# A change to a kernel

A Trainium2 kernel in Tile for eight cores. Each change is traced through the code before it is run; then its result is given, and at the end why.

## The inputs

From the reference program:

~~~python
kernel_name = 'mk_conv_preact_d2_conv_nchw384_e232f1'
def setup_float32(seed: int = 0):
    np.random.seed(seed)
    _w = jnp.asarray
    def _rec_inputs():
        import jax
        import jax.numpy as jnp
        _gk = jax.random.key(0)
        x = -0.0001538 + 1 * jax.random.normal(jax.random.fold_in(_gk, 1), (16, 384, 32, 32), jnp.float32)
        return x
    x = _rec_inputs()
    def _L0_conv_setup():
        import jax, jax.numpy as jnp
        import numpy as np
        B, C, H, W = (16, 384, 32, 32)
        NUM_HEADS = 8
        HEAD_DIM = C // NUM_HEADS
        SCALE = HEAD_DIM ** (-0.5)
        key = jax.random.key(0)
        k0, k1, k2, k3 = jax.random.split(key, 4)
        s = 0.02
        return {'x': jax.random.normal(k0, (B, C, H, W), dtype=jnp.float32), 'w_qkv': jax.random.normal(k1, (3 * C, C), dtype=jnp.float32) * s, 'w_proj': jax.random.normal(k2, (C, C), dtype=jnp.float32) * s, 'b_proj': jax.random.normal(k3, (C,), dtype=jnp.float32) * s}
    _L0_conv_all = _L0_conv_setup()
    _L0_conv_in = {k: v for k, v in _L0_conv_all.items() if k in ('w_qkv', 'w_proj', 'b_proj', )}
    del _L0_conv_all
    def _L1_conv_setup():
        import jax, jax.numpy as jnp
        import numpy as np
        STRIDE = 1
        PAD = 3
        def _dwconv(x, w, stride, pad):
            C = x.shape[1]
            return jax.lax.conv_general_dilated(x, w, window_strides=(stride, stride), padding=[(pad, pad), (pad, pad)], dimension_numbers=('NCHW', 'OIHW', 'NCHW'), feature_group_count=C)
        key = jax.random.key(0)
        k1, k2 = jax.random.split(key)
        x = jax.random.normal(k1, (16, 384, 64, 64), dtype=jnp.float32)
        k_sz = 7
        fan_out = 1 * k_sz * k_sz
        std = np.sqrt(2.0 / fan_out).astype(np.float32)
        weight = jax.random.normal(k2, (384, 1, k_sz, k_sz), dtype=jnp.float32) * std
        return {'x': x, 'weight': weight}
    _L1_conv_all = _L1_conv_setup()
    _L1_conv_in = {k: v for k, v in _L1_conv_all.items() if k in ('weight', )}
    del _L1_conv_all
    return {
        "x": x,
        "L0_conv_w_qkv": _L0_conv_in["w_qkv"],
        "L0_conv_w_proj": _L0_conv_in["w_proj"],
        "L0_conv_b_proj": _L0_conv_in["b_proj"],
        "L1_conv_weight": _L1_conv_in["weight"],
    }
def setup_inputs():
    return {k: jnp.asarray(v).astype(jnp.bfloat16) for k, v in setup_float32(0).items()}
~~~

## The kernel

This version passes the check below.

~~~python
import concourse.bass as bass
import concourse.tile as tile
from concourse import mybir
from concourse.masks import make_identity
from concourse.replica_groups import get_cc_xor_peer_info
BF = mybir.dt.bfloat16
I32 = mybir.dt.int32
F32 = mybir.dt.float32
ALU = mybir.AluOpType
AF = mybir.ActivationFunctionType
AX = mybir.AxisListType
POOL = mybir.EngineType.Pool
SP = mybir.EngineType.SP
PSUM = bass.MemoryType.PSUM
DRAM = bass.MemoryType.DRAM
C, N, D, NH = 384, 1024, 48, 8
G = [list(range(8))]
SCALE = D ** -0.5
EPS = 1e-5
LO, HI = 1e-30, 1e30
HP = 4000
NOSYNC = mybir.DependencyInfo(mybir.DependencyClass.NoSync, mybir.DependencyReason.DATA)
PEE, ACTE, DVEE = mybir.EngineType.PE, mybir.EngineType.Activation, mybir.EngineType.DVE
def input_shard_spec():
    return {
        "x": (("core_a", "core_b", "hbm"), None, None, None),
        "L1_conv_weight": (("core_a", "core_b", "hbm"), None, None, None),
    }
def bc(ap, shape):
    return ap.broadcast_to(shape)
def kernel(tc, ins, outs):
    nc = tc.nc
    V, S, T, P = nc.vector, nc.scalar, nc.tensor, nc.gpsimd
    x, wqkv, wproj = ins["x"], ins["L0_conv_w_qkv"], ins["L0_conv_w_proj"]
    bproj, wconv = ins["L0_conv_b_proj"], ins["L1_conv_weight"]
    out = outs[0]
    from contextlib import ExitStack
    with ExitStack() as es:
        cst = es.enter_context(tc.tile_pool(name="cst", bufs=1))
        wk = es.enter_context(tc.tile_pool(name="wk", bufs=2))
        ps = es.enter_context(tc.tile_pool(name="ps", bufs=2, space=PSUM))
        dr = es.enter_context(tc.tile_pool(name="dr", bufs=1, space=DRAM))
        S.preload_act_table_set("natural_log_exp_and_others")
        xr = []
        for i in range(2):
            t = cst.tile([128, 3, N], BF, name=f"xr{i}")
            xr.append(t)
        xv = [x[i].rearrange("(t p) h w -> p t (h w)", p=128) for i in range(2)]
        for t in range(3):
            nc.sync.dma_start(out=xr[0][:, t], in_=xv[0][:, t])
        wraw = wk.tile([128, 9, C], BF, tag="gt", name="wraw")
        nc.scalar.dma_start(out=wraw[:], in_=wqkv[:, :].rearrange("(t p) c -> p t c", p=128))
        wpraw = wk.tile([128, 3, C], BF, tag="send", bufs=1, name="wpraw")
        nc.scalar.dma_start(out=wpraw[:], in_=wproj[:, :].rearrange("(t p) c -> p t c", p=128))
        nc.sync.dma_start(out=xr[1][:], in_=xv[1])
        biasb = cst.tile([128, C], BF, name="biasb")
        nc.scalar.dma_start(out=biasb[:], in_=bproj[:].partition_broadcast(128))
        cw = cst.tile([48, 49], BF, name="cw")
        nc.scalar.dma_start(out=cw[:], in_=wconv[:, :, :, :].rearrange("c o h w -> c (o h w)"))
        ident = cst.tile([128, 128], BF, name="ident")
        make_identity(nc, ident[:])
        ones1 = cst.tile([128, 1], BF, name="ones1")
        V.memset(ones1[:], 1.0)
        Gm = cst.tile([128, 3, C], F32, name="Gm")
        P.memset(Gm[:], 1.0)
        for t in range(3):
            g3 = Gm[:, t].rearrange("p (g j) -> p g j", j=12)
            P.affine_select(out=g3, in_=g3, pattern=[[-12, 32], [0, 12]], compare_op=ALU.is_ge,
                            fill=0.0, base=128 * t, channel_multiplier=1)
            P.affine_select(out=g3, in_=g3, pattern=[[12, 32], [0, 12]], compare_op=ALU.is_ge,
                            fill=0.0, base=11 - 128 * t, channel_multiplier=-1)
        S4 = cst.tile([48, 4], F32, name="S4")
        P.memset(S4[:], 1.0 / (12 * N))
        P.affine_select(out=S4[:], in_=S4[:], pattern=[[-12, 4]], compare_op=ALU.is_ge,
                        fill=0.0, base=0, channel_multiplier=1)
        P.affine_select(out=S4[:], in_=S4[:], pattern=[[12, 4]], compare_op=ALU.is_ge,
                        fill=0.0, base=11, channel_multiplier=-1)
        ones48 = cst.tile([48, 128], F32, name="ones48")
        V.memset(ones48[:], 1.0)
        onesf = cst.tile([128, 1], F32, name="onesf")
        V.memset(onesf[:], 1.0)
        mhalf = cst.tile([128, 1], F32, name="mhalf")
        V.memset(mhalf[:], -0.5)
        bank = ps.tile([128, 512], F32, tag="bank", bufs=1, name="bank")
        T.matmul(bank[:, 0:128], ident[:], ident[:], start=True, stop=True, skip_group_check=True)
        WqT = cst.tile([128, 3, 4, 128], BF, name="WqT")
        WkT = cst.tile([128, 3, 4, 128], BF, name="WkT")
        WvT = cst.tile([128, 3, C], BF, name="WvT")
        WpT = cst.tile([128, 3, C], BF, name="WpT")
        V.memset(WqT[:], 0.0)
        V.memset(WkT[:], 0.0)
        def wtr(q3):
            for k in range(3):
                pt = ps.tile([128, 3, 128], BF, tag="mm", name="pt")
                for j in range(3):
                    src = wraw[:, q3 * 3 + j] if q3 < 3 else wpraw[:, j]
                    T.transpose(pt[:, j], src[:, 128 * k:128 * k + 128], ident[:])
                flat = pt[:].rearrange("p a b -> p (a b)")
                if q3 < 2:
                    dst = (WqT, WkT)[q3][:, k].rearrange("p a (h z) -> p (a h) z", z=64)[:, :, 0:48]
                    S.copy(dst, flat.rearrange("p (h d) -> p h d", d=48))
                else:
                    S.copy((WvT if q3 == 2 else WpT)[:, k], flat)
        xh = []
        def gn1(i):
            st = wk.tile([128, 3, 2, 6], F32, tag="bnst", name="st")
            mv = wk.tile([128, 3, 2], F32, tag="bnmv", name="mv")
            for t in range(3):
                for h in range(2):
                    V.bn_stats(st[:, t, h], xr[i][:, t, 512 * h:512 * h + 512])
                V.bn_aggr(mv[:, t], st[:, t])
            e2 = wk.tile([128, 3, 2], F32, tag="bne2", name="e2")
            V.tensor_tensor(e2[:, :, 1], mv[:, :, 0], mv[:, :, 0], ALU.mult)
            V.tensor_tensor(e2[:, :, 1], e2[:, :, 1], mv[:, :, 1], ALU.add)
            V.tensor_copy(e2[:, :, 0], mv[:, :, 0])
            pg = ps.tile([128, 3, 2], F32, tag="mm", name="pg")
            for t2 in range(3):
                srcs = [t for t in range(3) if abs(t - t2) <= 1]
                for n_, t in enumerate(srcs):
                    T.matmul(pg[:, t2], Gm[:, t, 128 * t2:128 * t2 + 128], e2[:, t],
                             start=(n_ == 0), stop=(n_ == len(srcs) - 1))
            gs = wk.tile([128, 3, 2], F32, tag="gs", name="gs")
            V.tensor_scalar(gs[:], pg[:], 1.0 / 12, None, ALU.mult)
            ab = wk.tile([128, 2, 3], F32, tag="ab", name="ab")
            V.tensor_tensor(ab[:, 0], gs[:, :, 0], gs[:, :, 0], ALU.mult)
            V.tensor_tensor(ab[:, 0], gs[:, :, 1], ab[:, 0], ALU.subtract)
            rsqrt(ab[:, 0], ab[:, 0], i == 1)
            V.tensor_tensor(ab[:, 1], gs[:, :, 0], ab[:, 0], ALU.mult)
            V.tensor_scalar(ab[:, 1], ab[:, 1], -1.0, None, ALU.mult)
            xt = wk.tile([128, 3, N], BF, tag="xh", bufs=1, name="xt")
            for t in range(3):
                if i == 0 and t == 1:
                    S.activation(xt[:, t], xr[i][:, t], AF.Identity, bias=ab[:, 1, t:t + 1], scale=ab[:, 0, t:t + 1])
                    continue
                V.tensor_scalar(xt[:, t], xr[i][:, t], ab[:, 0, t:t + 1], ab[:, 1, t:t + 1], ALU.mult, ALU.add)
            return xt
        def rsqrt(o, v, pool=False):
            V.tensor_scalar(o, v, 0.0, EPS, ALU.max, ALU.add)
            if pool:
                P.tensor_tensor(o, o, bc(mhalf[:], [128, o.shape[1]]), ALU.pow)
                return
            S.activation(o, o, AF.Ln)
            S.activation(o, o, AF.Exp, scale=-0.5)
        W49 = cst.tile([48, 4, 49], F32, name="W49")
        Wpad = wk.tile([48, 64, 15], BF, tag="pe", bufs=4, name="Wpad")
        V.memset(Wpad[:], 0.0)
        def rot(dst, src):
            d3 = W49[:, dst].rearrange("c (a b) -> c a b", b=7)
            s3 = src.rearrange("c (a b) -> c a b", b=7)
            for i in range(7):
                P.tensor_copy(d3[:, i, :], s3[:, :, 6 - i])
        Tz = cst.tile([128, 48, 12, 32], BF, name="Tz")
        def toeplitz():
            P.tensor_copy(W49[:, 0], cw[:])
            rot(1, W49[:, 0])
            P.tensor_tensor(W49[:, 0], W49[:, 0], W49[:, 1], ALU.add)
            rot(1, W49[:, 0])
            rot(2, W49[:, 1])
            P.tensor_tensor(W49[:, 0], W49[:, 0], W49[:, 2], ALU.add)
            P.tensor_scalar(Wpad[:, 28:35, 4:11].rearrange("c x y -> c y x"),
                            W49[:, 0].rearrange("c (y x) -> c y x", x=7), 0.25, 0.0, ALU.mult, ALU.add)
            wd = dr.tile([48, 64 * 15], BF, name="wd")
            nc.sync.dma_start(out=wd[:], in_=Wpad[:].rearrange("c x y -> c (x y)"))
            we = dr.tile([32, 48, 484], BF, name="we")
            wdap = wd[:]
            nc.sync.dma_start(out=we[:].rearrange("x c u -> c x u"),
                              in_=bass.AP(wdap.tensor, wdap.offset + 31 * 15, [[960, 48], [-15, 32], [1, 484]]))
            CH = 16
            for c0 in range(0, 48, CH):
                stg = wk.tile([128, CH, 480], BF, tag="gt", name="stg")
                for yi in range(4):
                    nc.sync.dma_start(out=stg[32 * yi:32 * yi + 32], in_=we[:, c0:c0 + CH, 3 - yi:483 - yi])
                for cc in range(CH):
                    P.tensor_copy(Tz[:, c0 + cc], stg[:, cc].rearrange("p (x u) -> p u x", u=15)[:, 0:12, :])
        qT = {}
        kT = {}
        Vt = [None]
        Ot = {}
        def qk_proj(i, xt, p):
            for nm, W, lst in (("q", WqT, qT), ("k", WkT, kT)):
                dst = wk.tile([128, N], BF, tag=f"{nm}{p}", bufs=2, name=f"{nm}T")
                for h in range(2):
                    pp = ps.tile([128, 512], F32, tag="mm", name="pp")
                    for k in range(3):
                        T.matmul(pp[:], W[:, k, p], xt[:, k, 512 * h:512 * h + 512], start=(k == 0), stop=(k == 2))
                    if i == 0 and p == 0 and nm == "q":
                        S.copy(dst[:, 512 * h:512 * h + 512], pp[:])
                    else:
                        V.tensor_copy(dst[:, 512 * h:512 * h + 512], pp[:])
                lst[i, p] = dst
        def v_proj(i, xt):
            vt = wk.tile([128, 8, 8, 49], BF, tag="vt", name="vt")
            P.memset(vt[:, :, :, 48:49], 1.0)
            for m in range(8):
                pp = ps.tile([128, 512], F32, tag="mm", name="pp")
                for k in range(3):
                    T.matmul(pp[:, 0:C], xt[:, k, 128 * m:128 * m + 128], WvT[:, k], start=(k == 0), stop=(k == 2))
                V.tensor_copy(vt[:, m, :, 0:48], pp[:, 0:C].rearrange("p (h d) -> p h d", d=48))
            return vt
        def attn(i, nh, p, vt, O, rall):
            av = ps.tile([128, 4, 2, 49], F32, tag="av", bufs=1, name="av")
            for m in range(8):
                sp = ps.tile([128, 2, 512], F32, tag="s", name="sp")
                for a in range(2):
                    T.matmul(sp[:, a], kT[i, p][64 * a:64 * a + 48, 128 * m:128 * m + 128],
                             qT[i, p][64 * a:64 * a + 48, 512 * nh:512 * nh + 512], start=True, stop=True)
                pe = wk.tile([128, 2, 512], BF, tag="pe", bufs=4, name="pe")
                S.activation(pe[:], sp[:], AF.Exp, scale=SCALE)
                for a in range(2):
                    for n_ in range(4):
                        lm = T.matmul(av[:, n_, a], pe[:, a, 128 * n_:128 * n_ + 128], vt[:, m, 2 * p + a],
                                 start=(m == 0 and a == 0 and n_ == 0), stop=(m == 7), skip_group_check=True)
            rc = rall[:, nh, p]
            av8 = av[:].rearrange("p n a d -> p (n a) d")
            V.reciprocal(rc, av8[:, :, 48])
            V.tensor_tensor(O[:, :, 96 * p:96 * p + 96].rearrange("p n (a d) -> p n a d", d=48),
                            av[:, :, :, 0:48],
                            bc(rc.rearrange("p (n a) -> p n a", a=2).unsqueeze(3), [128, 4, 2, 48]), ALU.mult)
            return lm
        def flags(halves, rall, col):
            h0, hn = halves[0], len(halves)
            ok = wk.tile([128, 64], F32, tag="ok", name="ok")
            r2 = rall[:, h0:h0 + hn].rearrange("p h a b -> p (h a b)")
            V.tensor_scalar(ok[:, 0:32 * hn], r2, LO, None, ALU.is_ge)
            V.scalar_tensor_tensor(ok[:, 0:32 * hn], r2, HI, ok[:, 0:32 * hn], ALU.is_le, ALU.mult)
            os_ = wk.tile([128, 1], F32, tag="os_", name="os_")
            V.reduce_sum(os_[:], ok[:, 0:32 * hn], axis=AX.X)
            pf = bank[0:1, col:col + 1]
            T.matmul(pf, os_[:], onesf[:], start=False, stop=True, skip_group_check=True)
            of = wk.tile([1, 2], F32, tag="of", name="of")
            V.tensor_copy(of[:, 0:1], pf)
            return of
        def guard(i, halves, vt, Os, of, after):
            hn = len(halves)
            oi = wk.tile([1, 1], I32, tag="oi", name="oi")
            if after is None:
                V.tensor_copy(oi[:], of[:, 0:1])
            else:
                V.tensor_scalar(of[:, 1:2], after, 0.0, None, ALU.is_ge)
                V.tensor_tensor(oi[:], of[:, 0:1], of[:, 1:2], ALU.max)
            cnt = nc.values_load(oi[0:1, 0:1], engines=[PEE, ACTE, DVEE], min_val=0, max_val=4096 * hn)
            with tc.If(cnt < 4096 * hn, preferred_fallthrough_block=False):
                for nh in halves:
                    for n_ in range(4):
                        for h in range(8):
                            p, a = h // 2, h % 2
                            n0 = 512 * nh + 128 * n_
                            sp = ps.tile([128, 2, 512], F32, tag="s", name="sp")
                            for hf in range(2):
                                T.matmul(sp[:, hf], qT[i, p][64 * a:64 * a + 48, n0:n0 + 128],
                                         kT[i, p][64 * a:64 * a + 48, 512 * hf:512 * hf + 512], start=True, stop=True)
                            mx = wk.tile([128, 2], F32, tag="mx", name="mx")
                            V.reduce_max(mx[:, 0:1], sp[:].rearrange("p a b -> p (a b)"), axis=AX.X)
                            V.tensor_scalar(mx[:, 1:2], mx[:, 0:1], -SCALE, None, ALU.mult)
                            pe = wk.tile([128, 2, 512], BF, tag="pe", bufs=4, name="pe")
                            S.activation(pe[:], sp[:], AF.Exp, scale=SCALE, bias=mx[:, 1:2])
                            pt = ps.tile([128, 8, 128], BF, tag="mm", name="pt")
                            pf2 = pe[:].rearrange("p a b -> p (a b)")
                            for m in range(8):
                                T.transpose(pt[:, m], pf2[:, 128 * m:128 * m + 128], ident[:])
                            pT = wk.tile([128, 8, 128], BF, tag="pe", bufs=4, name="pT")
                            V.tensor_copy(pT[:], pt[:])
                            av = ps.tile([128, 4, 2, 49], F32, tag="av", bufs=1, name="av")
                            for m in range(8):
                                T.matmul(av[:, 0, 0], pT[:, m], vt[:, m, h], start=(m == 0), stop=(m == 7))
                            V.reciprocal(mx[:, 0:1], av[:, 0, 0, 48:49])
                            V.tensor_scalar(Os[nh][:, n_, 48 * h:48 * h + 48], av[:, 0, 0, 0:48], mx[:, 0:1], None, ALU.mult)
        def post(i, nh, O, send, stps, tiles):
            for n_ in tiles:
                nt = 4 * nh + n_
                pt = ps.tile([128, 3, 128], BF, tag="mm", name="pt")
                for k in range(3):
                    T.transpose(pt[:, k], O[:, n_, 128 * k:128 * k + 128], ident[:])
                ot = wk.tile([128, 3, 128], BF, tag="ot", name="ot")
                V.tensor_copy(ot[:], pt[:])
                pp = ps.tile([128, 512], F32, tag="mm", name="pp")
                for k in range(3):
                    T.matmul(pp[:, 0:C], ot[:, k], WpT[:, k], start=(k == 0), stop=False, skip_group_check=True)
                for k in range(3):
                    T.matmul(pp[:, 128 * k:128 * k + 128], xr[i][:, k, 128 * nt:128 * nt + 128], ident[:],
                             start=False, stop=(k == 2), skip_group_check=True)
                V.tensor_tensor(send[:, :, 0, nt], pp[:, 0:C].rearrange("p (r c) -> p r c", c=48),
                                biasb[:].rearrange("p (r c) -> p r c", c=48), ALU.add)
                y = send[:, :, 0, nt]
                y2 = wk.tile([128, C], BF, tag="y2", name="y2")
                if i == 1 and nh == 1:
                    S.activation(y2[:].rearrange("p (r c) -> p r c", c=48), y, AF.Square)
                else:
                    (V if i else P).tensor_tensor(y2[:].rearrange("p (r c) -> p r c", c=48), y, y, ALU.mult)
                for k in range(8):
                    T.matmul(stps[0:48, k:k + 1], send[:, k, 0, nt], ones1[:],
                             start=False, stop=(nt == 7), skip_group_check=True)
                    T.matmul(stps[0:48, 8 + k:9 + k], y2[:, 48 * k:48 * k + 48], ones1[:],
                             start=False, stop=(nt == 7), skip_group_check=True)
        def post_tail(O, send, stps):
            ots, ys = [], []
            for n_ in range(4):
                pt = ps.tile([128, 3, 128], BF, tag="mm", name="pt")
                for k in range(3):
                    T.transpose(pt[:, k], O[:, n_, 128 * k:128 * k + 128], ident[:])
                ot = wk.tile([128, 3, 128], BF, tag="ott", bufs=4, name="ot")
                (S.copy if n_ % 2 else V.tensor_copy)(ot[:], pt[:])
                ots.append(ot)
            for j in range(2):
                pp = ps.tile([128, 2, 512], F32, tag="s", name="pp")
                for n_ in range(2):
                    nt = 4 + 2 * j + n_
                    for k in range(3):
                        T.matmul(pp[:, n_, 128 * k:128 * k + 128], xr[1][:, k, 128 * nt:128 * nt + 128], ident[:],
                                 start=(k == 0), stop=False, skip_group_check=True)
                    for k in range(3):
                        T.matmul(pp[:, n_, 0:C], ots[2 * j + n_][:, k], WpT[:, k], start=False, stop=(k == 2),
                                 skip_group_check=True)
                    V.tensor_tensor(send[:, :, 0, nt], pp[:, n_, 0:C].rearrange("p (r c) -> p r c", c=48),
                                    biasb[:].rearrange("p (r c) -> p r c", c=48), ALU.add)
                    y2 = wk.tile([128, C], BF, tag="ott", bufs=4, name="y2")
                    S.activation(y2[:].rearrange("p (r c) -> p r c", c=48), send[:, :, 0, nt], AF.Square)
                    ys.append(y2)
            for n_ in range(4):
                for k in range(8):
                    T.matmul(stps[0:48, k:k + 1], send[:, k, 0, 4 + n_], ones1[:],
                             start=False, stop=(n_ == 3), skip_group_check=True)
                for k in range(8):
                    T.matmul(stps[0:48, 8 + k:9 + k], ys[n_][:, 48 * k:48 * k + 48], ones1[:],
                             start=False, stop=(n_ == 3), skip_group_check=True)
        def finish(i, send, stps):
            sc = wk.tile([48, 2, 8, 4], F32, tag="sc", name="sc")
            V.tensor_tensor(sc[:], bc(stps[0:48, 0:16].rearrange("p (s r) -> p s r", s=2).unsqueeze(3), [48, 2, 8, 4]),
                            bc(S4[:].unsqueeze(1).unsqueeze(1), [48, 2, 8, 4]), ALU.mult)
            pg = ps.tile([128, 2, 32], F32, tag="mm", name="pg")
            T.matmul(pg[:].rearrange("p a b -> p (a b)"), ones48[:], sc[:].rearrange("p s r g -> p (s r g)"),
                     start=True, stop=True)
            m_ = wk.tile([128, 2, 32], F32, tag="m_", name="m_")
            V.tensor_copy(m_[:], pg[:])
            r_ = wk.tile([128, 32], F32, tag="r_", name="r_")
            V.tensor_tensor(r_[:], m_[:, 0], m_[:, 0], ALU.mult)
            V.tensor_tensor(r_[:], m_[:, 1], r_[:], ALU.subtract)
            rsqrt(r_[:], r_[:], i == 0)
            for r in range(8):
                yv = send[:, r, 0].rearrange("p b (g j) -> p b g j", j=12)
                zv = send[:, r, 1].rearrange("p b (g j) -> p b g j", j=12)
                mb = bc(m_[:, 0, 4 * r:4 * r + 4].unsqueeze(1).unsqueeze(3), [128, 8, 4, 12])
                rb = bc(r_[:, 4 * r:4 * r + 4].unsqueeze(1).unsqueeze(3), [128, 8, 4, 12])
                tmp = wk.tile([128, 8, 4, 12], BF, tag="ztmp", bufs=3, name="ztmp")
                E = P if r in (2, 5, 7) else V
                E.tensor_tensor(tmp[:], yv, mb, ALU.subtract)
                E.tensor_tensor(zv, tmp[:], rb, ALU.mult)
            rcv = wk.tile([128, 8, 2, 8, 48], BF, tag="rcv", bufs=1, name="rcv")
            with tc.collective(replica_groups=G, shared_outs=[rcv[:]], sems=1) as cc:
                (rv,) = cc.sems
                inc = cc.remote_dma_broadcast_einops(
                    rcv[:].rearrange("p r a b c -> p r (a b c)"), send[:].rearrange("p r a b c -> p r (a b c)"),
                    remote_sem=rv, rearrange="R p S f -> S p R f")
                cc.wait_inc(rv, inc, acquire=[rcv[:]])
            return rcv
        def new_gt():
            return wk.tile([128, 8, N], BF, tag="gt", bufs=2, name="gt")
        def conv(i, rcv, gt, g, after=None):
            z = rcv[:, :, 1]
            if True:
                o1 = wk.tile([128, 8, 8, 16], BF, tag="o1", name="o1")
                for hf in range(2):
                    pp = ps.tile([128, 8, 8, 8], F32, tag="mm", name="pc")
                    for c8 in range(8):
                        c = 16 * g + 8 * hf + c8
                        for n_, dl in enumerate((0, 1, -1)):
                            lo, hi = max(0, -dl), 8 - max(0, dl)
                            u = 4 - 4 * dl
                            mmi = T.matmul(pp[:, c8, :, lo:hi], Tz[:, c, u:u + 4, :].rearrange("p a b -> p (a b)"),
                                     z[:, :, lo + dl:hi + dl, c], start=(n_ == 0), stop=(n_ == 2),
                                     skip_group_check=True)
                            if after is not None:
                                tc.add_manual_dep(mmi.ins, after.ins.name, NOSYNC, reason="conv behind this unit")
                                after = None
                    V.tensor_tensor(o1[:, :, :, 8 * hf:8 * hf + 8],
                                    pp[:].rearrange("p c i b -> p b i c"),
                                    rcv[:, :, 0, :, 16 * g + 8 * hf:16 * g + 8 * hf + 8].rearrange("p i b c -> p b i c"),
                                    ALU.add)
                pt = ps.tile([128, 8, 128], BF, tag="mm", name="pt")
                for b in range(8):
                    T.transpose(pt[:, b], o1[:, b].rearrange("p i c -> p (i c)"), ident[:])
                (S.copy if i else V.tensor_copy)(gt[:, 0], pt[:].rearrange("p b n -> p (b n)"))
        def peer(arm, r):
            k = (arm.logical % 8) ^ r
            return get_cc_xor_peer_info(arm.logical, k, node_id_4=arm.node_id_4)
        def gsend(cc, rv, gt, first):
            for arm in tc.SwitchCoreId([POOL], n=256):
                me = arm.logical % 8
                if me:
                    p = peer(arm, 0)
                    cc.remote_dma(gt[:, me], gt[:, 0], remote_sem=rv, pid=p.peer_pid,
                                  routing_id=p.peer_routing_id, dma_engine_mask=p.peer_dma_mask)
                else:
                    if first:
                        cc.wait_entry_barrier(synchronizes=first)
                    tot = 0
                    for q in range(1, 8):
                        pi = get_cc_xor_peer_info(arm.logical ^ q, q, node_id_4=arm.node_id_4)
                        tot += bin(pi.peer_dma_mask).count("1")
                    cc.wait_inc(rv, tot, acquire=[gt[:, 1:8]])
        def store(i, gt, g):
            for arm in tc.SwitchCoreId([SP], n=256):
                if arm.logical % 8:
                    continue
                for r in range(8):
                    c0 = 48 * r + 16 * g
                    ov = out[:, :, :, :].rearrange("(m i) c h w -> i m c (h w)", i=2)[i, :, c0:c0 + 16]
                    nc.sync.dma_start(out=ov, in_=gt[:, r])
        def gather2(i, rcv, befores):
            gt = [new_gt(), new_gt()]
            conv(i, rcv, gt[0], 0, befores[0])
            with tc.collective(replica_groups=G, shared_outs=[gt[0][:, 1:8], gt[1][:, 1:8]], sems=2,
                               alternate_barrier_sems=True) as cc:
                gsend(cc, cc.sems[0], gt[0], [gt[0][:, 1:8], gt[1][:, 1:8]])
                store(i, gt[0], 0)
                conv(i, rcv, gt[1], 1, befores[1])
                gsend(cc, cc.sems[1], gt[1], None)
            store(i, gt[1], 1)
        def gather1(i, rcv, before):
            gt = new_gt()
            conv(i, rcv, gt, 2, before)
            with tc.collective(replica_groups=G, shared_outs=[gt[:, 1:8]], sems=1, alternate_barrier_sems=True) as cc:
                gsend(cc, cc.sems[0], gt, [gt[:, 1:8]])
            store(i, gt, 2)
        def new_img(i):
            return dict(stps=bank[:, 128 + 16 * i:144 + 16 * i],
                        send=wk.tile([128, 8, 2, 8, 48], BF, tag="send", bufs=1, name="send"))
        def new_O():
            return wk.tile([128, 4, C], BF, tag="O", bufs=3, name="O")
        def new_r():
            return wk.tile([128, 2, 4, 8], F32, tag="rall", name="rall")
        xt0 = None
        wtr(0)
        wtr(1)
        xt0 = gn1(0)
        qk_proj(0, xt0, 0)
        wtr(2)
        vt0 = v_proj(0, xt0)
        toeplitz()
        wtr(3)
        O0, r0 = [new_O(), None], new_r()
        xt1 = None
        for u in range(8):
            nh, p = u // 4, u % 4
            if u == 4:
                O0[1] = new_O()
            with tc.high_priority(offset=HP):
                attn(0, nh, p, vt0, O0[nh], r0)
            if u < 3:
                qk_proj(0, xt0, u + 1)
            if u == 3:
                xt1 = gn1(1)
                qk_proj(1, xt1, 0)
            if u == 4:
                vt1 = v_proj(1, xt1)
            if 5 <= u:
                qk_proj(1, xt1, u - 4)
        i0 = new_img(0)
        O1, r1 = [None, None], new_r()
        st = {}
        with tc.high_priority(offset=HP):
            f0 = flags([0, 1], r0, 200)
        def bg(u):
            if u == 0:
                guard(0, [0, 1], vt0, O0, f0, r1[0:1, 0, 0, 0:1])
                post(0, 0, O0[0], i0["send"], i0["stps"], range(4))
            elif u == 1:
                post(0, 1, O0[1], i0["send"], i0["stps"], range(4))
                st["rcv"] = finish(0, i0["send"], i0["stps"])
            if u == 3:
                with tc.high_priority(offset=HP):
                    st["f1"] = flags([0], r1, 201)
            if u == 4:
                guard(1, [0], vt1, O1, st["f1"], r1[0:1, 1, 0, 0:1])
            if u == 5:
                gather2(0, st["rcv"], [last[4], last[5]])
            if u == 6:
                st["i1"] = new_img(1)
                post(1, 0, O1[0], st["i1"]["send"], st["i1"]["stps"], range(4))
            if u == 7:
                gather1(0, st["rcv"], last[6])
        last = {}
        for u in range(8):
            nh, p = u // 4, u % 4
            if p == 0:
                O1[nh] = new_O()
            with tc.high_priority(offset=HP):
                last[u] = attn(1, nh, p, vt1, O1[nh], r1)
            bg(u)
        i1 = st["i1"]
        guard(1, [1], vt1, O1, flags([1], r1, 202), None)
        post_tail(O1[1], i1["send"], i1["stps"])
        rcv = finish(1, i1["send"], i1["stps"])
        gather2(1, rcv, [None, None])
        gather1(1, rcv, None)
~~~

## The check

Each version is built for the chip and then run in the instruction-level simulator with its race detector on. The run must end, and the outputs must be finite and agree with the reference within bounds. A version can fail by a data race, a semaphore race, a deadlock, NaN or inf, wrong values, a read of memory that it has not written, or a refusal by the build. The simulator fills memory that was never written with NaN and refuses most reads of bytes that still belong to an earlier tile. Tile gives a tile its slot at its first write; tiles of one tag take their slots in the order in which the code first writes them, while other ready work may be reordered; a deadlock over slots is found when the kernel is built.

## Change 1, to the kernel above

~~~diff
--- before.py
+++ after.py
@@ -19,6 +19,7 @@
 EPS = 1e-5
 LO, HI = 1e-30, 1e30
 HP = 4000
+PAY = 784
 NOSYNC = mybir.DependencyInfo(mybir.DependencyClass.NoSync, mybir.DependencyReason.DATA)
 PEE, ACTE, DVEE = mybir.EngineType.PE, mybir.EngineType.Activation, mybir.EngineType.DVE
 def input_shard_spec():
@@ -217,54 +218,40 @@
                             av[:, :, :, 0:48],
                             bc(rc.rearrange("p (n a) -> p n a", a=2).unsqueeze(3), [128, 4, 2, 48]), ALU.mult)
             return lm
-        def flags(halves, rall, col):
-            h0, hn = halves[0], len(halves)
+        def flags(rall, send):
             ok = wk.tile([128, 64], F32, tag="ok", name="ok")
-            r2 = rall[:, h0:h0 + hn].rearrange("p h a b -> p (h a b)")
-            V.tensor_scalar(ok[:, 0:32 * hn], r2, LO, None, ALU.is_ge)
-            V.scalar_tensor_tensor(ok[:, 0:32 * hn], r2, HI, ok[:, 0:32 * hn], ALU.is_le, ALU.mult)
+            r2 = rall[:].rearrange("p h a b -> p (h a b)")
+            V.tensor_scalar(ok[:], r2, LO, None, ALU.is_ge)
+            V.scalar_tensor_tensor(ok[:], r2, HI, ok[:], ALU.is_le, ALU.mult)
             os_ = wk.tile([128, 1], F32, tag="os_", name="os_")
-            V.reduce_sum(os_[:], ok[:, 0:32 * hn], axis=AX.X)
-            pf = bank[0:1, col:col + 1]
-            T.matmul(pf, os_[:], onesf[:], start=False, stop=True, skip_group_check=True)
-            of = wk.tile([1, 2], F32, tag="of", name="of")
-            V.tensor_copy(of[:, 0:1], pf)
-            return of
-        def guard(i, halves, vt, Os, of, after):
-            hn = len(halves)
-            oi = wk.tile([1, 1], I32, tag="oi", name="oi")
-            if after is None:
-                V.tensor_copy(oi[:], of[:, 0:1])
-            else:
-                V.tensor_scalar(of[:, 1:2], after, 0.0, None, ALU.is_ge)
-                V.tensor_tensor(oi[:], of[:, 0:1], of[:, 1:2], ALU.max)
-            cnt = nc.values_load(oi[0:1, 0:1], engines=[PEE, ACTE, DVEE], min_val=0, max_val=4096 * hn)
-            with tc.If(cnt < 4096 * hn, preferred_fallthrough_block=False):
-                for nh in halves:
-                    for n_ in range(4):
-                        for h in range(8):
-                            p, a = h // 2, h % 2
-                            n0 = 512 * nh + 128 * n_
-                            sp = ps.tile([128, 2, 512], F32, tag="s", name="sp")
-                            for hf in range(2):
-                                T.matmul(sp[:, hf], qT[i, p][64 * a:64 * a + 48, n0:n0 + 128],
-                                         kT[i, p][64 * a:64 * a + 48, 512 * hf:512 * hf + 512], start=True, stop=True)
-                            mx = wk.tile([128, 2], F32, tag="mx", name="mx")
-                            V.reduce_max(mx[:, 0:1], sp[:].rearrange("p a b -> p (a b)"), axis=AX.X)
-                            V.tensor_scalar(mx[:, 1:2], mx[:, 0:1], -SCALE, None, ALU.mult)
-                            pe = wk.tile([128, 2, 512], BF, tag="pe", bufs=4, name="pe")
-                            S.activation(pe[:], sp[:], AF.Exp, scale=SCALE, bias=mx[:, 1:2])
-                            pt = ps.tile([128, 8, 128], BF, tag="mm", name="pt")
-                            pf2 = pe[:].rearrange("p a b -> p (a b)")
-                            for m in range(8):
-                                T.transpose(pt[:, m], pf2[:, 128 * m:128 * m + 128], ident[:])
-                            pT = wk.tile([128, 8, 128], BF, tag="pe", bufs=4, name="pT")
-                            V.tensor_copy(pT[:], pt[:])
-                            av = ps.tile([128, 4, 2, 49], F32, tag="av", bufs=1, name="av")
-                            for m in range(8):
-                                T.matmul(av[:, 0, 0], pT[:, m], vt[:, m, h], start=(m == 0), stop=(m == 7))
-                            V.reciprocal(mx[:, 0:1], av[:, 0, 0, 48:49])
-                            V.tensor_scalar(Os[nh][:, n_, 48 * h:48 * h + 48], av[:, 0, 0, 0:48], mx[:, 0:1], None, ALU.mult)
+            V.reduce_sum(os_[:], ok[:], axis=AX.X)
+            V.tensor_copy(send["raw"][:, :, 768:PAY], bc(os_[:].unsqueeze(1), [128, 8, PAY - 768]))
+        def attn_max(i, halves, vt, Os):
+            for nh in halves:
+                for n_ in range(4):
+                    for h in range(8):
+                        p, a = h // 2, h % 2
+                        n0 = 512 * nh + 128 * n_
+                        sp = ps.tile([128, 2, 512], F32, tag="s", name="sp")
+                        for hf in range(2):
+                            T.matmul(sp[:, hf], qT[i, p][64 * a:64 * a + 48, n0:n0 + 128],
+                                     kT[i, p][64 * a:64 * a + 48, 512 * hf:512 * hf + 512], start=True, stop=True)
+                        mx = wk.tile([128, 2], F32, tag="mx", name="mx")
+                        V.reduce_max(mx[:, 0:1], sp[:].rearrange("p a b -> p (a b)"), axis=AX.X)
+                        V.tensor_scalar(mx[:, 1:2], mx[:, 0:1], -SCALE, None, ALU.mult)
+                        pe = wk.tile([128, 2, 512], BF, tag="pe", bufs=4, name="pe")
+                        S.activation(pe[:], sp[:], AF.Exp, scale=SCALE, bias=mx[:, 1:2])
+                        pt = ps.tile([128, 8, 128], BF, tag="mm", name="pt")
+                        pf2 = pe[:].rearrange("p a b -> p (a b)")
+                        for m in range(8):
+                            T.transpose(pt[:, m], pf2[:, 128 * m:128 * m + 128], ident[:])
+                        pT = wk.tile([128, 8, 128], BF, tag="pe", bufs=4, name="pT")
+                        V.tensor_copy(pT[:], pt[:])
+                        av = ps.tile([128, 4, 2, 49], F32, tag="av", bufs=1, name="av")
+                        for m in range(8):
+                            T.matmul(av[:, 0, 0], pT[:, m], vt[:, m, h], start=(m == 0), stop=(m == 7))
+                        V.reciprocal(mx[:, 0:1], av[:, 0, 0, 48:49])
+                        V.tensor_scalar(Os[nh][:, n_, 48 * h:48 * h + 48], av[:, 0, 0, 0:48], mx[:, 0:1], None, ALU.mult)
         def post(i, nh, O, send, stps, tiles):
             for n_ in tiles:
                 nt = 4 * nh + n_
@@ -323,7 +310,8 @@
                 for k in range(8):
                     T.matmul(stps[0:48, 8 + k:9 + k], ys[n_][:, 48 * k:48 * k + 48], ones1[:],
                              start=False, stop=(n_ == 3), skip_group_check=True)
-        def finish(i, send, stps):
+        def finish(i, im):
+            send, stps = im["send"], im["stps"]
             sc = wk.tile([48, 2, 8, 4], F32, tag="sc", name="sc")
             V.tensor_tensor(sc[:], bc(stps[0:48, 0:16].rearrange("p (s r) -> p s r", s=2).unsqueeze(3), [48, 2, 8, 4]),
                             bc(S4[:].unsqueeze(1).unsqueeze(1), [48, 2, 8, 4]), ALU.mult)
@@ -345,14 +333,15 @@
                 E = P if r in (2, 5, 7) else V
                 E.tensor_tensor(tmp[:], yv, mb, ALU.subtract)
                 E.tensor_tensor(zv, tmp[:], rb, ALU.mult)
-            rcv = wk.tile([128, 8, 2, 8, 48], BF, tag="rcv", bufs=1, name="rcv")
-            with tc.collective(replica_groups=G, shared_outs=[rcv[:]], sems=1) as cc:
+            raw = wk.tile([128, 8, PAY], BF, tag="rcv", bufs=1, name="rcv")
+            with tc.collective(replica_groups=G, shared_outs=[raw[:]], sems=1) as cc:
                 (rv,) = cc.sems
-                inc = cc.remote_dma_broadcast_einops(
-                    rcv[:].rearrange("p r a b c -> p r (a b c)"), send[:].rearrange("p r a b c -> p r (a b c)"),
-                    remote_sem=rv, rearrange="R p S f -> S p R f")
-                cc.wait_inc(rv, inc, acquire=[rcv[:]])
-            return rcv
+                inc = cc.remote_dma_broadcast_einops(raw[:], im["raw"][:], remote_sem=rv, rearrange="R p S f -> S p R f")
+                cc.wait_inc(rv, inc, acquire=[raw[:]])
+            fl = wk.tile([128, 1], F32, tag="fl", name="fl")
+            V.reduce_sum(fl[:], raw[:, :, 768], axis=AX.X)
+            T.matmul(bank[0:1, 400:401], fl[:], onesf[:], start=False, stop=True, skip_group_check=True)
+            return raw[:, :, 0:768].rearrange("p r (a b c) -> p r a b c", a=2, b=8)
         def new_gt():
             return wk.tile([128, 8, N], BF, tag="gt", bufs=2, name="gt")
         def conv(i, rcv, gt, g, after=None):
@@ -422,14 +411,16 @@
             with tc.collective(replica_groups=G, shared_outs=[gt[:, 1:8]], sems=1, alternate_barrier_sems=True) as cc:
                 gsend(cc, cc.sems[0], gt, [gt[:, 1:8]])
             store(i, gt, 2)
+        def new_send():
+            raw = wk.tile([128, 8, PAY], BF, tag="send", bufs=1, name="send")
+            return dict(raw=raw, send=raw[:, :, 0:768].rearrange("p r (a b c) -> p r a b c", a=2, b=8))
         def new_img(i):
-            return dict(stps=bank[:, 128 + 16 * i:144 + 16 * i],
-                        send=wk.tile([128, 8, 2, 8, 48], BF, tag="send", bufs=1, name="send"))
+            return dict(stps=bank[:, 128 + 16 * i:144 + 16 * i], i=i,
+                        **new_send())
         def new_O():
             return wk.tile([128, 4, C], BF, tag="O", bufs=3, name="O")
         def new_r():
             return wk.tile([128, 2, 4, 8], F32, tag="rall", name="rall")
-        xt0 = None
         wtr(0)
         wtr(1)
         xt0 = gn1(0)
@@ -450,36 +441,28 @@
                 qk_proj(0, xt0, u + 1)
             if u == 3:
                 xt1 = gn1(1)
+            if u == 5:
                 qk_proj(1, xt1, 0)
-            if u == 4:
+            if u == 6:
                 vt1 = v_proj(1, xt1)
-            if 5 <= u:
-                qk_proj(1, xt1, u - 4)
         i0 = new_img(0)
         O1, r1 = [None, None], new_r()
-        st = {}
-        with tc.high_priority(offset=HP):
-            f0 = flags([0, 1], r0, 200)
+        flags(r0, i0)
+        st, last = {}, {}
         def bg(u):
-            if u == 0:
-                guard(0, [0, 1], vt0, O0, f0, r1[0:1, 0, 0, 0:1])
-                post(0, 0, O0[0], i0["send"], i0["stps"], range(4))
-            elif u == 1:
-                post(0, 1, O0[1], i0["send"], i0["stps"], range(4))
-                st["rcv"] = finish(0, i0["send"], i0["stps"])
-            if u == 3:
+            if u < 3:
                 with tc.high_priority(offset=HP):
-                    st["f1"] = flags([0], r1, 201)
-            if u == 4:
-                guard(1, [0], vt1, O1, st["f1"], r1[0:1, 1, 0, 0:1])
-            if u == 5:
-                gather2(0, st["rcv"], [last[4], last[5]])
-            if u == 6:
+                    qk_proj(1, xt1, u + 1)
+            if u in (0, 1):
+                post(0, u, O0[u], i0["send"], i0["stps"], range(4))
+            elif u == 2:
+                st["rcv"] = finish(0, i0)
+            elif u == 4:
+                st["gt"] = gather2(0, st["rcv"], [last[3], last[4]])
                 st["i1"] = new_img(1)
                 post(1, 0, O1[0], st["i1"]["send"], st["i1"]["stps"], range(4))
-            if u == 7:
-                gather1(0, st["rcv"], last[6])
-        last = {}
+            elif u == 6:
+                gather1(0, st["rcv"], last[5])
         for u in range(8):
             nh, p = u // 4, u % 4
             if p == 0:
@@ -488,8 +471,23 @@
                 last[u] = attn(1, nh, p, vt1, O1[nh], r1)
             bg(u)
         i1 = st["i1"]
-        guard(1, [1], vt1, O1, flags([1], r1, 202), None)
         post_tail(O1[1], i1["send"], i1["stps"])
-        rcv = finish(1, i1["send"], i1["stps"])
+        flags(r1, i1)
+        rcv = finish(1, i1)
         gather2(1, rcv, [None, None])
         gather1(1, rcv, None)
+        oi = wk.tile([1, 1], I32, tag="oi", name="oi")
+        V.tensor_copy(oi[:], bank[0:1, 400:401])
+        full = 2 * 8 * 128 * 64
+        cnt = nc.values_load(oi[0:1, 0:1], min_val=0, max_val=full)
+        with tc.If(cnt < full, preferred_fallthrough_block=False):
+            for i in range(2):
+                Os = [new_O(), new_O()]
+                attn_max(i, [0, 1], (vt0, vt1)[i], Os)
+                im = new_img(i + 2)
+                V.memset(im["raw"][:, :, 768:PAY], 0.0)
+                for nh in range(2):
+                    post(i, nh, Os[nh], im["send"], im["stps"], range(4))
+                rcv = finish(i, im)
+                gather2(i, rcv, [None, None])
+                gather1(i, rcv, None)
~~~

### Trace

1. The hunks, in order.
 - `PAY = 784` is new.
 - `flags(rall, send)` counts good reciprocals into `os_` and writes them as bf16 to `send["raw"][:, :, 768:PAY]`; the `bank` matmul and the `of` tag go.
 - `guard` becomes `attn_max`, without register load or `tc.If`.
 - `finish` takes `im`; tag "rcv" holds `[128, 8, 784]`; tag "fl" and a matmul to `bank[0:1, 400:401]` are new.
 - `new_send` makes tag "send" `[128, 8, 784]`.
 - Image 1's projections move to u == 5, u == 6 and `bg(0..2)`; posts, `finish` and gathers move earlier.
 - A final `tc.If(cnt < full)` recomputes both images, collectives included.

2. Shapes of the payload. `raw[:, :, 0:768].rearrange("p r (a b c) -> p r a b c", a=2, b=8)` gives c = 768/16 = 48, as before; only the r step grows from 768 to 784 elements. `send[:, :, 0, nt]` is `[128, 8, 48]`, and `rcv[:, :, 1]` is `[128, 8, 8, 48]`. `rcv` and `send` are now access patterns, and every later use slices or rearranges them. The broadcast operands are both `[128, 8, 784]`, the rank that the einops string names.

3. Is every byte of `raw` written before the broadcast reads it? For image 0, `flags(r0, i0)` writes columns 768..783 for all eight r. `post(0, 0)` writes nt 0..3 and `post(0, 1)` nt 4..7 of plane a = 0. `finish` writes `zv` for r = 0..7, plane a = 1. Image 1 has `post(1, 0)` for nt 0..3, `post_tail` for nt 4..7, then `flags(r1, i1)` ahead of `finish(1, i1)`. In the conditional the memset fills 768..783. No byte is left out.

4. The flag operands. `os_[:].unsqueeze(1)` is `[128, 1, 1]` and broadcasts to `[128, 8, 16]`. A count of at most 64 is exact in bf16. `rall` is complete: each unit writes 8 values at `rall[:, nh, p]`, so 2·4·8 = 64. `ok[:]` is `[128, 64]`, the same width.

5. Does the count reach `full` on a good run? `reduce_sum` over `raw[:, :, 768]` adds eight sources: 8·64 = 512 per partition. The ones matmul sums 128 partitions: 65536. Two images give 131072, and `full = 2 * 8 * 128 * 64` = 131072. These are integers that fp32 holds exactly, so `cnt < full` is false and the branch is skipped.

6. Could `start=False` at column 400 add to rubbish? The first matmul, `bank[:, 0:128]` with `start=True`, clears the bits of that 2 KiB bank over all four quadrants, by the PSUM rules of the Trainium skill. Column 400 is untouched until `finish(0)`: overwrite with the bit clear; `finish(1)` adds. Columns 128..159 serve `stps`, 160..191 the conditional's images. No other tile uses tag "bank", so no second clearing occurs before the read. VectorE reading one PSUM element into I32 is legal, and Tile orders same-bank accesses of two engines.

7. Would cores disagree on the branch and strand a collective? Core S receives `raw[p, R, 768]` from every R, since each sender writes its flag into all eight destination rows. The total is the same on every core, so the branch is uniform.

8. Names before use. First loop: `xt1` is made at u = 3, `qT[1, 0]` at u = 5, `vt1` at u = 6. Second loop: `attn(1, 0, 0)` reads `qT[1, 0]`; `bg(0)` makes p = 1 ahead of `attn(1, 0, 1)`; `bg(2)` makes p = 3 ahead of u = 3. At `bg(4)`, `last[3]` and `last[4]` exist; at `bg(6)`, `last[5]` does. `st["gt"]` stores None and is never read.

9. Slots now that the guards' blocks are gone. Tag "O" has 3: O0[0], O0[1], O1[0], and O1[1], first written at u = 4, needs O0[0], released after `post(0, 0)` in `bg(0)`. That post needs "mm" and "send", neither held by unit 4. Convolution g = 0 stands behind `last[3]`, g = 1 behind `last[4]`; their "mm" tiles come after both posts of image 0, so unit 4 never waits on them. "xh" has one slot: `xt0` is last read by `qk_proj` at u = 2 and `v_proj`, earlier than `gn1(1)`. "send" goes wpraw, image 0, image 1; image 1's first write, at `bg(4)`, waits only for the broadcast of `bg(2)`. "rcv" is freed by `gather1(0)` at u = 6, ahead of `finish(1)`. No cycle closes.

10. Could the new PE matmul in `finish` lock cores? It waits on the local reduction and that on peers' broadcasts. A peer's broadcast depends among other things on its posts and `finish` arithmetic, all earlier than its own flag matmul, so the wait is likely not circular.

11. Space in bytes per partition, padded to 32. The constants: xr 12288, Tz 36864, the four weights 10752, Gm 4608, the rest 2592; 67104. Work: gt 32768, send 12544, rcv 12544, q/k 32768, vt 12544, O 9216, pe 8192, xh 6144, o1 4096, ott 3072, ot and y2 3072, ztmp 2304, rall/ok/sc/m_ 2048, the rest 1088; 142400. Total 209504 against about 208 KiB, the usable SBUF the Trainium skill gives. The margin is about 3,300, with growth of 512. It fits.

12. The conditional when built. `attn_max` takes two "pe" tiles per pass of four; two "O" tiles per image out of three, image 0's freed by its posts. `vt0`, `vt1`, `qT` and `kT` have two slots per tag and two tiles each, so nothing has replaced them. Six more collectives use at most eight more named semaphores, plus any for barriers. How the builder treats a collective or a core switch inside `tc.If` is not on the printed lines, so no finding rests on it.

13. Removed waits. `guard` held its register load and block boundary; the data orders of posts on `O` remain as tile dependencies. Without a mid-run rescue, correct values need only in-range reciprocals, and the passing thresholds are unchanged.

14. Weighing. No certain fault was found. The riskiest new access is the accumulated flag at column 400, closed by the initial `start=True` matmul and the matching 131072. The residual doubt is the build of collectives under the conditional. The forecast is a pass.

Verdict before the run: it passes the check (chance of passing: 71 in 100).

### Result

The version passed the check.

## Why change 1 passed

A near version read memory that it had not written, or went out of bounds:

~~~text
concourse.bass_interp.WorkerFailure: Worker process crashed during simulation: 6 (exit code 1)
Worker 6 raised RuntimeError: Attempt to read data for sbuf tensor send_1435 (id: 120) accessed memory that's potentially conflicting with
- wpraw_113 (line 54, id: 9)
~~~

From that version to this one:

~~~diff
--- before.py
+++ after.py
@@ -226,5 +226,5 @@
             os_ = wk.tile([128, 1], F32, tag="os_", name="os_")
             V.reduce_sum(os_[:], ok[:], axis=AX.X)
-            V.tensor_copy(send["raw"][:, :, 768:769], bc(os_[:].unsqueeze(1), [128, 8, 1]))
+            V.tensor_copy(send["raw"][:, :, 768:PAY], bc(os_[:].unsqueeze(1), [128, 8, PAY - 768]))
         def attn_max(i, halves, vt, Os):
             for nh in halves:
@@ -486,5 +486,5 @@
                 attn_max(i, [0, 1], (vt0, vt1)[i], Os)
                 im = new_img(i + 2)
-                V.memset(im["raw"][:, :, 768:769], 0.0)
+                V.memset(im["raw"][:, :, 768:PAY], 0.0)
                 for nh in range(2):
                     post(i, nh, Os[nh], im["send"], im["stps"], range(4))
~~~

The easiest place to break was the padding. `finish` broadcasts the whole of `im["raw"][:]`, 784 columns per row, while `post`, `post_tail` and the `zv` writes fill only columns 0..767. The remaining 16 are filled by `V.tensor_copy(send["raw"][:, :, 768:PAY], bc(os_[:].unsqueeze(1), [128, 8, PAY - 768]))`, and in the conditional by `V.memset(im["raw"][:, :, 768:PAY], 0.0)`.

The near version wrote only `768:769`, leaving columns 769..783 of every row unwritten though the broadcast still read them. Its message names a read of `send_1435` over bytes of `wpraw_113`. `wpraw` held the single "send" slot first; its 1152 elements per partition reach past row 0's padding, elements 769..783, if both start at the slot's base. In the printed code only the broadcast reads those columns, so that read is the broadcast. The deciding rule, that most reads of bytes still belonging to an earlier tile are refused, comes from the check's terms and the message.

The rest holds too: 8 × 64 × 128 × 2 = 131072 equals `full`. Column 400 starts with clear bits after the `start=True` matmul on `bank`; by the PSUM page of the Trainium skill the first add there overwrites.

On a chip. No chip run of this version is shown, and a pass in the simulator leaves that open.

The trace in hindsight. The forecast was right. Step 3 decided it, listing a writer for every column of `raw`, 768..783 included. One clause of step 1 is false: `finish(0)` moves later, from `bg(1)` to `bg(2)`, and the posts of image 0 stay in `bg(0)` and `bg(1)`; only `post(1, 0)` and the gathers of image 0 move earlier. Steps 8 and 9 use the right places, so nothing rested on it. Recounted: 65536 per image, 131072 in all; stps columns up to 191; space 67104 + 142400 = 209504 bytes against about 208 KiB; six collectives with eight named semaphores in the conditional.

The doubt that step 12 left open, on lines not printed, is settled as to the build: collectives and core switches inside `tc.If` are accepted. By step 5's count the branch is skipped when every reciprocal is in range, so the recomputation itself is likely not run. Step 14 called column 400 the riskiest access; the near version's failure shows the padding of step 3 was the nearer risk.

To carry over. When a send buffer is widened to carry a flag and is sent whole, check that every padded column is written in each tile that takes that slot, the fallback branch's tiles included, and not only the column that the receiver reads.
